# A change to a kernel

A Trainium2 kernel in Tile for eight cores. Each change is traced through the code before it is run; then its result is given, and at the end why.

## The inputs

From the reference program:

~~~python
kernel_name = 'mk_recurrent_d1_jaxref_r4_f74a61'
~~~

The reference program's inputs, by name, type and shape, before any split over the cores:

~~~text
L0_attn_x: bfloat16 [16, 512, 256]
L0_attn_W_down: bfloat16 [256, 128]
L0_attn_b_down: bfloat16 [128]
L0_attn_W_in: bfloat16 [128, 512]
L0_attn_conv_w: bfloat16 [256, 4]
L0_attn_conv_b: bfloat16 [256]
L0_attn_W_x: bfloat16 [256, 64]
L0_attn_W_dt: bfloat16 [32, 256]
L0_attn_b_dt: bfloat16 [256]
L0_attn_A_log: bfloat16 [256, 16]
L0_attn_D_skip: bfloat16 [256]
L0_attn_W_out: bfloat16 [256, 128]
L0_attn_ln_g: bfloat16 [128]
L0_attn_ln_b: bfloat16 [128]
L0_attn_W_up: bfloat16 [128, 256]
L0_attn_b_up: bfloat16 [256]
L0_ffn_gate: bfloat16 [256, 8]
L0_ffn_W1: bfloat16 [8, 256, 512]
L0_ffn_b1: bfloat16 [8, 512]
L0_ffn_W2: bfloat16 [8, 512, 256]
L0_ffn_b2: bfloat16 [8, 256]
~~~

## The kernel

This version passes the check below.

~~~python
from contextlib import ExitStack
from concourse import mybir, bass
from concourse.masks import make_identity
AF = mybir.ActivationFunctionType
Op = mybir.AluOpType
AX = mybir.AxisListType
BF = mybir.dt.bfloat16
F32 = mybir.dt.float32
ET = mybir.EngineType
D = 256
BD = 128
NST = 16
E = 8
H = 512
L = 512
NB = 2
T = NB * L
SEGS = ((0, 0, 512, 4, 512, 0), (1, 0, 384, 4, 384, 0), (1, 384, 128, 16, 130, 2))
UNITS = [(si, ng, d) for si, (_, _, _, gn, _, _) in enumerate(SEGS) for ng in range(NST // gn) for d in range(2)]
NU = len(UNITS)
ESET = "natural_log_exp_and_others"
def input_shard_spec():
    return {"L0_attn_x": (("core_a", "core_b", "hbm"), None, None)}
def kernel(tc, ins, outs):
    nc = tc.nc
    v, s, g, pe, sy = nc.vector, nc.scalar, nc.gpsimd, nc.tensor, nc.sync
    ins = {k: a[tuple(slice(None) for _ in a.shape)] for k, a in ins.items()}
    out = outs[0][:, :, :]
    P = "L0_attn_"
    xbc_d = nc.dram_tensor("xbc_d", (NB, 32, L), BF)
    gt_d = nc.dram_tensor("gt_d", (NB, E, L), BF)
    with ExitStack() as es:
        cp = es.enter_context(tc.sbuf_pool(name="const", bufs=1))
        wk = es.enter_context(tc.sbuf_pool(name="work", bufs=2))
        pp = es.enter_context(tc.psum_pool(name="ps", bufs=1))
        es.enter_context(tc.manual_schedule(engines={ET.PE, ET.Activation, ET.DVE, ET.Pool, ET.SP}))
        def mm(dtype=F32, shape=(128, 512)):
            return pp.tile(list(shape), dtype, name="mm", tag="mm", bufs=4)
        def dep(a, b):
            tc.add_manual_dep(a.ins, b.ins.name, mybir.DependencyInfo(mybir.DependencyClass.Sync, mybir.DependencyReason.DATA), reason="order")
        x_sb = cp.tile([128, 8, D], BF, name="x_sb")
        xsrc = ins[P + "x"].rearrange("b (j p) d -> p (b j) d", p=128)
        w_in = cp.tile([128, 512], BF, name="w_in")
        gate = cp.tile([128, 2, E], BF, name="gate")
        convw = wk.tile([128, 256, 4], BF, name="convw", tag="yz", bufs=1)
        w_down = cp.tile([128, 2, BD], BF, name="w_down")
        vec = cp.tile([128, 11], BF, name="vec")
        w_x = cp.tile([128, 2, 64], BF, name="w_x")
        w_dt = cp.tile([32, 256], BF, name="w_dt")
        alog = cp.tile([128, 2, NST], BF, name="alog")
        w1 = [cp.tile([128, 2, H], BF, name=f"w1_{e}") for e in range(E)]
        w2 = [cp.tile([128, 4, D], BF, name=f"w2_{e}") for e in range(E)]
        b1r = cp.tile([128, E, 128], BF, name="b1r")
        b2r = cp.tile([8, D], BF, name="b2r")
        w_out = cp.tile([128, 2, BD], BF, name="w_out")
        w_up = cp.tile([128, D], BF, name="w_up")
        w1s = ins["L0_ffn_W1"].rearrange("e (k p) h -> p e k h", p=128)
        w2s = ins["L0_ffn_W2"].rearrange("e (k p) d -> p e k d", p=128)
        def ld(o, i):
            sy.dma_start(out=o, in_=i)
        def load_expert(e):
            ld(w1[e][:], w1s[:, e])
            ld(w2[e][:], w2s[:, e])
        es.enter_context(nc.allow_non_contiguous_dma(reason="per-partition vectors"))
        for h in range(4):
            (sy if h % 2 == 0 else s).dma_start(out=x_sb[:, 2 * h:2 * h + 2, :], in_=xsrc[:, 2 * h:2 * h + 2, :])
        s.dma_start(out=w_in[:], in_=ins[P + "W_in"])
        s.dma_start(out=gate[:], in_=ins["L0_ffn_gate"].rearrange("(k p) e -> p k e", p=128))
        ld(w_down[:], ins[P + "W_down"].rearrange("(k p) m -> p k m", p=128))
        ld(vec[:, 0:1], ins[P + "b_down"].unsqueeze(1))
        ld(convw[:].rearrange("p d k -> p (d k)"), ins[P + "conv_w"].flatten().unsqueeze(0).to_broadcast([128, 1024]))
        ld(vec[:, 1:3], ins[P + "conv_b"].rearrange("(k p) -> p k", p=128))
        ld(w_x[:], ins[P + "W_x"].rearrange("(k p) m -> p k m", p=128))
        ld(w_dt[:], ins[P + "W_dt"])
        ld(vec[:, 3:5], ins[P + "b_dt"].rearrange("(k p) -> p k", p=128))
        ld(alog[:], ins[P + "A_log"].rearrange("(k p) n -> p k n", p=128))
        ld(vec[:, 5:7], ins[P + "D_skip"].rearrange("(k p) -> p k", p=128))
        b1v = ins["L0_ffn_b1"].rearrange("e (m h) -> m e h", m=4)
        for r in range(4):
            ld(b1r[32 * r:32 * r + 1], b1v[r:r + 1])
        ld(b2r[:], ins["L0_ffn_b2"])
        load_expert(0)
        load_expert(1)
        ld(vec[:, 7:8], ins[P + "ln_g"].unsqueeze(1))
        ld(vec[:, 8:9], ins[P + "ln_b"].unsqueeze(1))
        ld(vec[:, 9:11], ins[P + "b_up"].rearrange("(k p) -> p k", p=128))
        ld(w_out[:], ins[P + "W_out"].rearrange("(k p) m -> p k m", p=128))
        ld(w_up[:], ins[P + "W_up"])
        ident = cp.tile([128, 128], BF, name="ident")
        make_identity(nc, ident[:])
        ones = cp.tile([128, 512], BF, name="ones")
        eps = cp.tile([128, 1], F32, name="eps")
        mhalf = cp.tile([128, 4], F32, name="mhalf")
        hp = cp.tile([128, NB, 4 + L], BF, name="hp")
        inv128 = cp.tile([128, 128], BF, name="inv128")
        dA = [cp.tile([128, 2080], F32, name=f"dA{i}") for i in range(3)]
        junk = cp.tile([128, 1], F32, name="junk")
        v.memset(eps[:], 1e-5)
        v.memset(ones[:], 1.0)
        v.memset(mhalf[:], -0.5)
        v.memset(hp[:, :, 0:4], 0.0)
        v.memset(inv128[:], 1.0 / BD)
        for t in dA:
            v.memset(t[:, 0:2048].rearrange("p (n t) -> p n t", n=4)[:, :, 0:1], 0.0)
        s.activation(junk[:], eps[:], AF.Sqrt)
        def warm(n):
            w = mm()
            for _ in range(n):
                pe.matmul(w[:], lhsT=ones[:, 0:128], rhs=ones[:], start=True, stop=True)
        st = cp.tile([128, 8, 6], F32, name="st")
        mv = cp.tile([128, 8, 2], F32, name="mv")
        rstd = cp.tile([128, 8], F32, name="rstd")
        sd = cp.tile([128, 8], F32, name="sd")
        xn = wk.tile([128, 8, D], BF, name="xn", tag="hc", bufs=2)
        xnT = cp.tile([128, 2, T], BF, name="xnT")
        xT = wk.tile([128, 2, T], BF, name="xT", tag="hs", bufs=2)
        vecf = cp.tile([128, 11], F32, name="vecf")
        wk4 = cp.tile([128, 4, 256], BF, name="wk4")
        def transposes(src, j2):
            pt = mm(BF, (128, 2, 2, 128))
            for jj in range(2):
                for k in range(2):
                    pe.transpose(pt[:, k, jj, :], src[:, 2 * j2 + jj, 128 * k:128 * k + 128], ident[:])
            return pt
        def evac(eng, dst, j2, pt):
            o, i = dst[:, :, 256 * j2:256 * j2 + 256], pt[:].rearrange("p k j t -> p k (j t)")
            if eng is s:
                s.copy(o, i)
            else:
                v.tensor_copy(out=o, in_=i)
        def stats(*js):
            for j in js:
                v.bn_stats(out=st[:, j, :], in_=x_sb[:, j, :])
        def aggr(b):
            for j in range(4 * b, 4 * b + 4):
                v.bn_aggr(out=mv[:, j, :], in_=st[:, j, :])
        def norm(*js):
            for j in js:
                v.tensor_scalar(out=xn[:, j, :], in0=x_sb[:, j, :], scalar1=mv[:, j, 0:1], scalar2=rstd[:, j:j + 1],
                                op0=Op.subtract, op1=Op.mult)
        xc = cp.tile([128, 2, NB, L], BF, name="xc")
        zs = cp.tile([128, 2, NB, L], BF, name="zs")
        dt = cp.tile([128, 2, NB, L], BF, name="dt")
        dtx = cp.tile([128, 2, NB, L], BF, name="dtx")
        xd = cp.tile([64, NB, L], BF, name="xd")
        def down(b, eng):
            ph = mm()
            for k in range(2):
                pe.matmul(ph[:], lhsT=w_down[:, k, :], rhs=xnT[:, k, L * b:L * b + L], start=(k == 0), stop=(k == 1))
            if eng is s:
                s.activation(hp[:, b, 4:4 + L], ph[:], AF.Identity, bias=vecf[:, 0:1])
            else:
                v.tensor_scalar(out=hp[:, b, 4:4 + L], in0=ph[:], scalar1=vecf[:, 0:1], scalar2=None, op0=Op.add)
        def conv(b, d):
            pc = mm()
            for k in range(4):
                pe.matmul(pc[:], lhsT=wk4[:, k, 128 * d:128 * d + 128], rhs=hp[:, b, 1 + k:1 + k + L], start=(k == 0), stop=(k == 3))
            s.activation(xc[:, d, b, :], pc[:], AF.Silu, bias=vecf[:, 1 + d:2 + d])
        def zproj(b, d):
            pz = mm()
            pe.matmul(pz[:], lhsT=w_in[:, 256 + 128 * d:384 + 128 * d], rhs=hp[:, b, 4:4 + L], start=True, stop=True)
            s.activation(zs[:, d, b, :], pz[:], AF.Silu)
        def xproj(b):
            px = mm(F32, (64, 512))
            for d in range(2):
                pe.matmul(px[:], lhsT=w_x[:, d, :], rhs=xc[:, d, b, :], start=(d == 0), stop=(d == 1))
            v.tensor_copy(out=xd[:, b, :], in_=px[:])
            ld(xbc_d[b], xd[32:64, b, :])
        def dtproj(b):
            for d in range(2):
                pd = mm()
                pe.matmul(pd[:], lhsT=w_dt[:, 128 * d:128 * d + 128], rhs=xd[0:32, b, :], start=True, stop=True)
                s.activation(dt[:, d, b, :], pd[:], AF.Softplus, bias=vecf[:, 3 + d:4 + d])
        def dtxmul(b, d):
            v.tensor_tensor(out=dtx[:, d, b, :], in0=dt[:, d, b, :], in1=xc[:, d, b, :], op=Op.mult)
        cs = cp.tile([128, E], F32, name="cs")
        lgt = cp.tile([128, 8, E], F32, name="lgt")
        t8 = cp.tile([128, 8, E], F32, name="t8")
        u8 = cp.tile([128, 8, E], F32, name="u8")
        mx = cp.tile([128, 8, 8], F32, name="mx")
        sm = cp.tile([128, 8], F32, name="sm")
        gb = cp.tile([128, NB, 4, E], BF, name="gb")
        gbc = [cp.tile([128, E, L], BF, name=f"gbc{b}") for b in range(NB)]
        gT = cp.tile([8, NB, L], BF, name="gT")
        sel8 = cp.tile([8, 2, 128], BF, name="sel8")
        B8 = [128, 8, E]
        def logits(lg_ps, js):
            for j in js:
                for k in range(2):
                    pe.matmul(lg_ps[:, j, :], lhsT=xT[:, k, 128 * j:128 * j + 128], rhs=gate[:, k, :], start=(k == 0), stop=(k == 1))
        def gate1(lg_ps):
            v.tensor_copy(out=cs[:], in_=lg_ps[:, 8, :])
            v.tensor_tensor(out=t8[:], in0=mv[:, :, 0:1].to_broadcast(B8), in1=cs[:].unsqueeze(1).to_broadcast(B8), op=Op.mult)
            v.tensor_tensor(out=lgt[:], in0=lg_ps[:, 0:8, :], in1=t8[:], op=Op.subtract)
            v.tensor_tensor(out=lgt[:], in0=lgt[:], in1=rstd[:].unsqueeze(2).to_broadcast(B8), op=Op.mult)
            for j in range(8):
                v.max(out=mx[:, j, :], in_=lgt[:, j, :])
            v.tensor_tensor(out=t8[:], in0=lgt[:], in1=mx[:, :, 0:1].to_broadcast(B8), op=Op.subtract)
            v.tensor_tensor(out=lgt[:], in0=lgt[:], in1=mx[:, :, 1:2].to_broadcast(B8), op=Op.is_ge)
        def gate_tanh():
            s.activation(t8[:], t8[:], AF.Tanh, scale=0.5)
        def gate2():
            v.tensor_scalar(out=u8[:], in0=t8[:], scalar1=-1.0, scalar2=1.0, op0=Op.mult, op1=Op.add)
            v.reciprocal(out=u8[:], in_=u8[:])
            v.scalar_tensor_tensor(out=t8[:].rearrange("p a b -> p (a b)"), in0=t8[:].rearrange("p a b -> p (a b)"), scalar=1.0,
                                   in1=u8[:].rearrange("p a b -> p (a b)"), op0=Op.add, op1=Op.mult)
            v.reduce_sum(out=sm[:], in_=t8[:], axis=AX.X)
            v.reciprocal(out=sm[:], in_=sm[:])
            v.tensor_tensor(out=t8[:], in0=t8[:], in1=lgt[:], op=Op.mult)
            v.tensor_tensor(out=t8[:], in0=t8[:], in1=sm[:].unsqueeze(2).to_broadcast(B8), op=Op.mult)
            v.reduce_sum(out=sm[:], in_=t8[:], axis=AX.X)
            v.tensor_scalar(out=sm[:], in0=sm[:], scalar1=1e-12, scalar2=None, op0=Op.max)
            v.reciprocal(out=sm[:], in_=sm[:])
            v.tensor_tensor(out=gb[:].rearrange("p b j e -> p (b j) e"), in0=t8[:], in1=sm[:].unsqueeze(2).to_broadcast(B8), op=Op.mult)
        def gate3():
            gt_ps = mm(BF, (8, NB, L))
            for b in range(NB):
                for j in range(4):
                    pe.transpose(gt_ps[:, b, 128 * j:128 * j + 128], gb[:, b, j, :], ident[:])
            v.tensor_copy(out=gT[:], in_=gt_ps[:])
            ld(gt_d[:, :, :].rearrange("b e t -> e b t"), gT[:])
        def gate_pe(e):
            pg = mm()
            pe.matmul(pg[:], lhsT=sel8[:, e, :], rhs=gT[:, 0, :], start=True, stop=True)
            v.tensor_copy(out=gbc[0][:, e, :], in_=pg[:])
        def gate_bc(b, e0, e1):
            ld(gbc[b][:, e0:e1], gt_d[b, e0:e1].unsqueeze(0).to_broadcast([128, e1 - e0, L]))
        Am = cp.tile([128, 2, NST], F32, name="Am")
        diagD = cp.tile([128, 2, 128], BF, name="diagD")
        carry = cp.tile([128, 2, NST], BF, name="carry")
        ypsum = {}
        bcs = {}
        bxs = {}
        hts = {}
        hcs = {}
        def geo(u):
            si, ng, d = UNITS[u]
            b, t0, n, gn, w, pad = SEGS[si]
            return si, ng, d, b, t0, n, gn, w, pad
        def view(t, u):
            _, _, _, _, _, n, gn, w, pad = geo(u)
            return t[:, 0:gn * w].rearrange("p (n t) -> p n t", n=gn)
        def bcload(si, ng, which, i0=0, i1=None):
            b, t0, n, gn, w, pad = SEGS[si]
            i1 = i1 or gn
            key = (si, ng, which)
            if key not in bcs:
                bcs[key] = wk.tile([128, 2048], BF, name="bt" if which == 0 else "ct")
            o = bcs[key][:, 0:gn * n].rearrange("p (n t) -> p n t", n=gn)[:, i0:i1]
            n0 = 16 * which + ng * gn
            ld(o, xbc_d[b, n0 + i0:n0 + i1, t0:t0 + n].unsqueeze(0).to_broadcast([128, i1 - i0, n]))
        def bcview(si, ng, which):
            b, t0, n, gn, w, pad = SEGS[si]
            return bcs[(si, ng, which)][:, 0:gn * n].rearrange("p (n t) -> p n t", n=gn)
        def dazero(u):
            _, _, _, _, _, n, gn, w, pad = geo(u)
            v.memset(view(dA[u % 3], u)[:, :, 0:max(pad, 1)], 0.0)
        def exps(u, i0=0, i1=None):
            si, ng, d, b, t0, n, gn, w, pad = geo(u)
            o = view(dA[u % 3], u)
            c0 = 0 if pad else 1
            for i in range(i0, i1 or gn):
                s.activation(o[:, i, pad + c0:pad + n], dt[:, d, b, t0 + c0:t0 + n], AF.Exp, scale=Am[:, d, ng * gn + i:ng * gn + i + 1])
        def bmul(u, eng, i0=0, i1=None):
            si, ng, d, b, t0, n, gn, w, pad = geo(u)
            i1 = i1 or gn
            if i0 == 0:
                bxs[u] = wk.tile([128, 2080], BF, name="bx", bufs=3)
            eng.tensor_tensor(out=view(bxs[u], u)[:, i0:i1, pad:pad + n],
                              in0=dtx[:, d, b, t0:t0 + n].unsqueeze(1).to_broadcast([128, i1 - i0, n]),
                              in1=bcview(si, ng, 0)[:, i0:i1], op=Op.mult)
        def scan(u, i0=0, i1=None):
            si, ng, d, b, t0, n, gn, w, pad = geo(u)
            i1 = i1 or gn
            if i0 == 0:
                hts[u] = wk.tile([128, 2080], BF, name="ht")
                if pad:
                    v.tensor_copy(out=view(bxs[u], u)[:, :, 0:pad], in_=carry[:, d, :].unsqueeze(2).to_broadcast([128, NST, pad]))
            f = lambda t: t[:, i0 * w:i1 * w]
            v.tensor_tensor_scan(out=f(hts[u]), data0=f(dA[u % 3]), data1=f(bxs[u]), initial=0.0, op0=Op.mult, op1=Op.add)
        def keep(u):
            si, ng, d, b, t0, n, gn, w, pad = geo(u)
            if si == 1:
                v.tensor_copy(out=carry[:, d, ng * gn:ng * gn + gn], in_=view(hts[u], u)[:, :, n - 1])
        def cmul(u, i0=0, i1=None):
            si, ng, d, b, t0, n, gn, w, pad = geo(u)
            i1 = i1 or gn
            if i0 == 0:
                hcs[u] = wk.tile([128, 2048], BF, name="hc", tag="hc", bufs=2)
            o = hcs[u][:, 0:gn * n].rearrange("p (n t) -> p n t", n=gn)
            v.tensor_tensor(out=o[:, i0:i1], in0=view(hts[u], u)[:, i0:i1, pad:pad + n], in1=bcview(si, ng, 1)[:, i0:i1], op=Op.mult)
        def ysum(u, i0=0, i1=None):
            si, ng, d, b, t0, n, gn, w, pad = geo(u)
            i1 = i1 or gn
            if t0 == 0 and ng == 0 and i0 == 0:
                ypsum[(b, d)] = pp.tile([128, L], F32, name=f"y{d}", tag=f"y{d}")
            yp = ypsum[(b, d)][:, t0:t0 + n]
            if ng == 0 and i0 == 0:
                pe.matmul(yp, lhsT=diagD[:, d, :], rhs=xc[:, d, b, t0:t0 + n], start=True, stop=False)
            hv = hcs[u][:, 0:gn * n].rearrange("p (n t) -> p n t", n=gn)
            for i in range(i0, i1):
                pe.matmul(yp, lhsT=ident[:], rhs=hv[:, i, :], start=False, stop=(ng * gn + i == NST - 1))
        oacc = {}
        xgs = {}
        hss = {}
        rel = [None]
        def xgate(f, eng):
            b, e = f // E, f % E
            xgs[f] = wk.tile([128, 2, L], BF, name="xg")
            eng.tensor_tensor(out=xgs[f][:], in0=xnT[:, :, L * b:L * b + L],
                              in1=gbc[b][:, e, :].unsqueeze(1).to_broadcast([128, 2, L]), op=Op.mult)
        def ffn1(f):
            b, e = f // E, f % E
            hs = hss[f] = wk.tile([128, 4, L], BF, name="hs", tag="hs", bufs=2)
            ph = [mm() for _ in range(4)]
            for m in range(4):
                i = pe.matmul(ph[m][:], lhsT=b1r[32 * m:32 * m + 1, e, :], rhs=gbc[b][32 * m:32 * m + 1, e, :], start=True, stop=False)
                if rel[0] is not None:
                    dep(i, rel[0])
            for m in range(4):
                for k in range(2):
                    pe.matmul(ph[m][:], lhsT=w1[e][:, k, 128 * m:128 * m + 128], rhs=xgs[f][:, k, :], start=False, stop=(k == 1))
                rel[0] = s.activation(hs[:, m, :], ph[m][:], AF.Relu)
        def ffn2(f):
            b, e = f // E, f % E
            if e == 0:
                oacc[b] = [pp.tile([128, L], F32, name=f"oacc{dh}", tag=f"oacc{dh}") for dh in range(2)]
                for dh in range(2):
                    pe.matmul(oacc[b][dh][:], lhsT=b2r[:, 128 * dh:128 * dh + 128], rhs=gT[:, b, :], start=True, stop=False)
            for k in range(4):
                for dh in range(2):
                    pe.matmul(oacc[b][dh][:], lhsT=w2[e][:, k, 128 * dh:128 * dh + 128], rhs=hss[f][:, k, :],
                              start=False, stop=(e == E - 1 and k == 3))
        wo_c = cp.tile([128, 2, BD], BF, name="wo_c")
        wom = cp.tile([128, 2], F32, name="wom")
        wup_g = cp.tile([128, D], BF, name="wup_g")
        biasT = cp.tile([128, 2], F32, name="biasT")
        every = cp.tile([128, 8 * 4 * D], BF, name="every")
        def tail_weights():
            g.tensor_scalar(out=wup_g[:], in0=w_up[:], scalar1=vecf[:, 7:8], scalar2=None, op0=Op.mult)
            v.reduce_sum(out=wom[:], in_=w_out[:], axis=AX.X)
            v.tensor_scalar(out=wom[:], in0=wom[:], scalar1=1.0 / BD, scalar2=None, op0=Op.mult)
            for k in range(2):
                v.tensor_scalar(out=wo_c[:, k], in0=w_out[:, k], scalar1=wom[:, k:k + 1], scalar2=None, op0=Op.subtract)
            pb = mm(F32, (128, 2))
            for dh in range(2):
                pe.matmul(pb[:, dh:dh + 1], lhsT=w_up[:, 128 * dh:128 * dh + 128], rhs=vec[:, 8:9], start=True, stop=True)
            v.tensor_tensor(out=biasT[:], in0=pb[:], in1=vecf[:, 9:11], op=Op.add)
        gsT = {}
        tl = {}
        def ffn_end(b):
            gsT[b] = wk.tile([128, 2, L], BF, name="gsT", bufs=1)
            for dh in range(2):
                s.activation(gsT[b][:, dh, :], oacc[b][dh][:], AF.Silu)
            s.preload_act_table_set(ESET)
        def fin_yz(si):
            b, t0, n = SEGS[si][0:3]
            tl[si] = dict(yz=wk.tile([128, 2, L], BF, name="yz", tag="yz", bufs=1))
            for d in range(2):
                v.tensor_tensor(out=tl[si]["yz"][:, d, 0:n], in0=ypsum[(b, d)][:, t0:t0 + n], in1=zs[:, d, b, t0:t0 + n], op=Op.mult)
        def fin_out(si):
            n, t = SEGS[si][2], tl[si]
            pm = mm()
            for d in range(2):
                pe.matmul(pm[:, 0:n], lhsT=wo_c[:, d, :], rhs=t["yz"][:, d, 0:n], start=(d == 0), stop=(d == 1))
            t["mc"] = wk.tile([128, L], BF, name="mc", bufs=1)
            t["sq"] = wk.tile([128, L], BF, name="sq", bufs=1)
            s.activation(t["sq"][:, 0:n], pm[:, 0:n], AF.Square)
            s.copy(t["mc"][:, 0:n], pm[:, 0:n])
        def fin_var(si):
            n, t = SEGS[si][2], tl[si]
            pv = mm()
            pe.matmul(pv[:, 0:n], lhsT=inv128[:], rhs=t["sq"][:, 0:n], start=True, stop=True)
            rs = wk.tile([128, L], F32, name="rs", bufs=1)
            s.activation(rs[:, 0:n], pv[:, 0:n], AF.Ln, bias=eps[:])
            s.activation(rs[:, 0:n], rs[:, 0:n], AF.Exp, scale=-0.5)
            t["mcn"] = wk.tile([128, L], BF, name="mcn", bufs=1)
            v.tensor_tensor(out=t["mcn"][:, 0:n], in0=t["mc"][:, 0:n], in1=rs[:, 0:n], op=Op.mult)
        def fin_up(si):
            (b, t0, n), t = SEGS[si][0:3], tl[si]
            t["pr"] = wk.tile([128, 2, L], BF, name="pr", bufs=1)
            for dh in range(2):
                pu = mm()
                pe.matmul(pu[:, 0:n], lhsT=wup_g[:, 128 * dh:128 * dh + 128], rhs=t["mcn"][:, 0:n], start=True, stop=True)
                v.scalar_tensor_tensor(out=t["pr"][:, dh, 0:n], in0=pu[:, 0:n], scalar=biasT[:, dh:dh + 1],
                                       in1=gsT[b][:, dh, t0:t0 + n], op0=Op.add, op1=Op.mult)
        def fin_tok(si):
            (b, t0, n), t = SEGS[si][0:3], tl[si]
            t["ob"] = wk.tile([128, 4, D], BF, name="ob", bufs=1)
            nj = n // 128
            for j0 in range(0, nj, 2):
                jn = min(2, nj - j0)
                po = mm(F32, (128, 2, D))
                for j in range(j0, j0 + jn):
                    for dh in range(2):
                        c = slice(128 * dh, 128 * dh + 128)
                        pe.matmul(po[:, j - j0, c], lhsT=ident[:], rhs=x_sb[:, 4 * b + t0 // 128 + j, c], start=True, stop=False)
                        pe.matmul(po[:, j - j0, c], lhsT=t["pr"][:, dh, 128 * j:128 * j + 128], rhs=ident[:],
                                  start=False, stop=True)
                s.copy(t["ob"][:, j0:j0 + jn, :], po[:, 0:jn, :])
        def ev_view(si):
            b, t0, n = SEGS[si][0:3]
            f = n // 128 * D
            o = 8 * (t0 // 128 * D)
            return every[:, o:o + 8 * f].rearrange("p (r f) -> p r f", r=8), f
        def exchange(cc, recv, si):
            ev, f = ev_view(si)
            cc.remote_dma_broadcast_einops(ev, tl[si]["ob"][:].rearrange("p j d -> p (j d)")[:, 0:f], remote_sem=recv, repeat="R p f -> S p R f")
            cc.wait_inc(recv, 16, acquire=[ev])
        def store(si):
            b, t0, n = SEGS[si][0:3]
            ev, f = ev_view(si)
            dst = out.rearrange("(r b) t d -> b r t d", b=NB)[b][:, t0:t0 + n, :].rearrange("r (j p) d -> p r j d", p=128)
            if n == 128:
                ld(dst[:, :, 0, :], ev)
            else:
                for r in range(8):
                    ld(dst[:, r], ev[:, r, :].rearrange("p (j d) -> p j d", d=D))
        stats(0)
        warm(4)
        lg_ps = pp.tile([128, 9, E], F32, name="lg", tag="y0")
        stats(1)
        pts = [transposes(x_sb, 0)]
        evac(s, xT, 0, pts[0])
        stats(2, 3)
        pts.append(transposes(x_sb, 1))
        aggr(0)
        s.activation(sd[:, 0:4], mv[:, 0:4, 1], AF.Sqrt, bias=eps[:])
        evac(s, xT, 1, pts[1])
        s.preload_act_table_set("silu_and_others")
        stats(4)
        pts.append(transposes(x_sb, 2))
        pts.append(transposes(x_sb, 3))
        v.reciprocal(out=rstd[:, 0:4], in_=sd[:, 0:4])
        norm(0, 1, 2, 3)
        evac(s, xT, 2, pts[2])
        warm(2)
        g.tensor_copy(out=vecf[:, 0:5], in_=vec[:, 0:5])
        g.tensor_tensor(out=wk4[:], in0=w_in[:, 0:256].unsqueeze(1).to_broadcast([128, 4, 256]),
                        in1=convw[:].rearrange("p d k -> p k d"), op=Op.mult)
        pts.append(transposes(xn, 0))
        evac(s, xnT, 0, pts[4])
        pts.append(transposes(xn, 1))
        evac(v, xnT, 1, pts[5])
        down(0, s)
        evac(s, xT, 3, pts[3])
        stats(5, 6, 7)
        aggr(1)
        v.tensor_scalar(out=sd[:, 4:8], in0=mv[:, 4:8, 1], scalar1=1e-5, scalar2=None, op0=Op.add)
        g.tensor_tensor(out=rstd[:, 4:8], in0=sd[:, 4:8], in1=mhalf[:], op=Op.pow)
        zproj(0, 0)
        logits(lg_ps, range(0, 8))
        for k in range(2):
            pe.matmul(lg_ps[:, 8, :], lhsT=ones[:, 0:128], rhs=gate[:, k, :], start=(k == 0), stop=(k == 1))
        conv(0, 0)
        norm(4, 5, 6, 7)
        conv(0, 1)
        p2, p3 = transposes(xn, 2), transposes(xn, 3)
        evac(v, xnT, 2, p2)
        evac(v, xnT, 3, p3)
        gate1(lg_ps)
        xproj(0)
        for w in range(2):
            for i0 in (0, 2):
                bcload(0, 0, w, i0, i0 + 2)
        gate_tanh()
        down(1, v)
        zproj(0, 1)
        conv(1, 0)
        gate2()
        zproj(1, 0)
        conv(1, 1)
        gate3()
        gate_bc(0, 2, 4)
        dtproj(0)
        g.tensor_copy(out=sel8[:], in_=ident[0:8, 0:2].unsqueeze(2).to_broadcast([8, 2, 128]))
        for e in range(2):
            gate_pe(e)
        xproj(1)
        zproj(1, 1)
        dtxmul(0, 0)
        xgate(0, v)
        dtproj(1)
        bmul(0, v, 0, 2)
        s.preload_act_table_set(ESET)
        s.activation(Am[:], alog[:], AF.Exp)
        g.tensor_scalar(out=Am[:], in0=Am[:], scalar1=-1.0, scalar2=None, op0=Op.mult)
        g.tensor_copy(out=vecf[:, 5:11], in_=vec[:, 5:11])
        for k in range(2):
            g.tensor_scalar(out=diagD[:, k], in0=ident[:], scalar1=vecf[:, 5 + k:6 + k], scalar2=None, op0=Op.mult)
        xgate(1, g)
        load_expert(2)
        bcload(0, 1, 0)
        bcload(0, 1, 1)
        gate_bc(0, 4, 8)
        exps(0)
        dtxmul(0, 1)
        bmul(0, v, 2, 4)
        scan(0, 0, 2)
        scan(0, 2, 4)
        bmul(1, v)
        exps(1)
        dtxmul(1, 0)
        dtxmul(1, 1)
        load_expert(3)
        PAIRS = [(0, k) for k in range(4)] + [(1, k) for k in range(4)] + [(2, 0)]
        dve_us = {0: 5.6, 1: 4.3, 2: 5.7}
        pieces = []
        def mamba(u):
            if u % 2 == 0 and u // 2 + 2 < len(PAIRS):
                bcload(*PAIRS[u // 2 + 2], 0)
            if u + 2 < NU:
                if u + 2 >= 8 and (u + 2 < 11 or u + 2 >= 16):
                    dazero(u + 2)
                exps(u + 2)
                bmul(u + 2, v if u + 2 == 4 else g)
            if u > 0:
                scan(u)
                cmul(u - 1)
                keep(u)
            if u % 2 == 0 and 0 < u // 2 and u // 2 + 1 < len(PAIRS):
                bcload(*PAIRS[u // 2 + 1], 1)
        def ffn(f, ys):
            ffn1(f)
            if f + 2 < 2 * E:
                xgate(f + 2, g)
            for u in ys:
                ysum(u)
            if f > 0:
                ffn2(f - 1)
            if f + 4 < E:
                load_expert(f + 4)
            if f == 1:
                gate_bc(1, 0, 4)
                tail_weights()
            if f == 3:
                gate_bc(1, 4, 8)
        tP, tD = 0.0, 4.0
        u = f = 0
        done = []
        left = []
        while u < 16 or f < 2 * E:
            if f < 2 * E and (tP <= tD or u >= 16):
                ys = [k for k, t in left if t <= tP + 3.0]
                left = [(k, t) for k, t in left if t > tP + 3.0]
                ffn(f, ys)
                tP += 4.7 + 1.05 * len(ys)
                done += ys
                if f == E:
                    ffn_end(0)
                    tP += 0.5
                if pieces:
                    pieces.pop(0)()
                if 7 in ys:
                    pieces = [lambda: fin_yz(0), lambda: fin_out(0), lambda: fin_var(0), lambda: fin_up(0), lambda: fin_tok(0)]
                f += 1
            else:
                mamba(u)
                tD += dve_us[UNITS[u][0]]
                if u > 0:
                    left.append((u - 1, tD))
                u += 1
        for p in pieces:
            p()
        with tc.collective(replica_groups=[list(range(8))], shared_outs=[every[:]], sems=1) as cc:
            exchange(cc, cc.sems[0], 0)
        store(0)
        ffn2(2 * E - 1)
        ffn_end(1)
        cmul(15)
        for k, _ in left:
            ysum(k)
        ysum(15)
        scan(16)
        fin_yz(1)
        fin_out(1)
        fin_var(1)
        cmul(16)
        ysum(16)
        scan(17, 0, 8)
        fin_up(1)
        fin_tok(1)
        with tc.collective(replica_groups=[list(range(8))], shared_outs=[every[:]], sems=2) as cc:
            exchange(cc, cc.sems[0], 1)
            store(1)
            scan(17, 8, 16)
            cmul(17, 0, 8)
            ysum(17, 0, 8)
            cmul(17, 8, 16)
            ysum(17, 8, 16)
            fin_yz(2)
            fin_out(2)
            fin_var(2)
            fin_up(2)
            fin_tok(2)
            exchange(cc, cc.sems[1], 2)
        store(2)
~~~

## The check

Each version is built for the chip and then run in the instruction-level simulator with its race detector on. The run must end, and the outputs must be finite and agree with the reference within bounds. A version can fail by a data race, a semaphore race, a deadlock, NaN or inf, wrong values, a read of memory that it has not written, or a refusal by the build. The simulator fills memory that was never written with NaN and refuses most reads of bytes that still belong to an earlier tile. Tile gives a tile its slot at its first write; tiles of one tag take their slots in the order in which the code first writes them, while other ready work may be reordered; a deadlock over slots is found when the kernel is built.

## Change 1, to the kernel above

~~~diff
--- before.py
+++ after.py
@@ -342,6 +342,7 @@
             v.tensor_scalar(out=wom[:], in0=wom[:], scalar1=1.0 / BD, scalar2=None, op0=Op.mult)
             for k in range(2):
                 v.tensor_scalar(out=wo_c[:, k], in0=w_out[:, k], scalar1=wom[:, k:k + 1], scalar2=None, op0=Op.subtract)
+        def tail_bias():
             pb = mm(F32, (128, 2))
             for dh in range(2):
                 pe.matmul(pb[:, dh:dh + 1], lhsT=w_up[:, 128 * dh:128 * dh + 128], rhs=vec[:, 8:9], start=True, stop=True)
@@ -416,99 +417,91 @@
             else:
                 for r in range(8):
                     ld(dst[:, r], ev[:, r, :].rearrange("p (j d) -> p j d", d=D))
-        stats(0)
         warm(4)
-        lg_ps = pp.tile([128, 9, E], F32, name="lg", tag="y0")
-        stats(1)
+        stats(0, 1)
         pts = [transposes(x_sb, 0)]
-        evac(s, xT, 0, pts[0])
         stats(2, 3)
         pts.append(transposes(x_sb, 1))
+        evac(s, xT, 0, pts[0])
         aggr(0)
         s.activation(sd[:, 0:4], mv[:, 0:4, 1], AF.Sqrt, bias=eps[:])
         evac(s, xT, 1, pts[1])
-        s.preload_act_table_set("silu_and_others")
         stats(4)
+        g.tensor_tensor(out=wk4[:], in0=w_in[:, 0:256].unsqueeze(1).to_broadcast([128, 4, 256]),
+                        in1=convw[:].rearrange("p d k -> p k d"), op=Op.mult)
+        g.tensor_copy(out=vecf[:, 0:5], in_=vec[:, 0:5])
         pts.append(transposes(x_sb, 2))
-        pts.append(transposes(x_sb, 3))
         v.reciprocal(out=rstd[:, 0:4], in_=sd[:, 0:4])
         norm(0, 1, 2, 3)
-        evac(s, xT, 2, pts[2])
-        warm(2)
-        g.tensor_copy(out=vecf[:, 0:5], in_=vec[:, 0:5])
-        g.tensor_tensor(out=wk4[:], in0=w_in[:, 0:256].unsqueeze(1).to_broadcast([128, 4, 256]),
-                        in1=convw[:].rearrange("p d k -> p k d"), op=Op.mult)
+        warm(4)
         pts.append(transposes(xn, 0))
-        evac(s, xnT, 0, pts[4])
+        evac(s, xnT, 0, pts[3])
         pts.append(transposes(xn, 1))
-        evac(v, xnT, 1, pts[5])
+        evac(v, xnT, 1, pts[4])
+        warm(1)
         down(0, s)
-        evac(s, xT, 3, pts[3])
         stats(5, 6, 7)
         aggr(1)
-        v.tensor_scalar(out=sd[:, 4:8], in0=mv[:, 4:8, 1], scalar1=1e-5, scalar2=None, op0=Op.add)
-        g.tensor_tensor(out=rstd[:, 4:8], in0=sd[:, 4:8], in1=mhalf[:], op=Op.pow)
-        zproj(0, 0)
-        logits(lg_ps, range(0, 8))
+        s.activation(sd[:, 4:8], mv[:, 4:8, 1], AF.Sqrt, bias=eps[:])
+        s.preload_act_table_set("silu_and_others")
+        v.reciprocal(out=rstd[:, 4:8], in_=sd[:, 4:8])
+        for j in range(4, 8):
+            g.tensor_scalar(out=xn[:, j, :], in0=x_sb[:, j, :], scalar1=mv[:, j, 0:1], scalar2=rstd[:, j:j + 1],
+                            op0=Op.subtract, op1=Op.mult)
+        lg_ps = pp.tile([128, 9, E], F32, name="lg", tag="y0")
+        logits(lg_ps, range(0, 4))
+        pts.append(transposes(x_sb, 3))
+        evac(v, xT, 2, pts[2])
+        evac(v, xT, 3, pts[5])
+        conv(0, 0)
+        conv(0, 1)
+        logits(lg_ps, range(4, 8))
         for k in range(2):
             pe.matmul(lg_ps[:, 8, :], lhsT=ones[:, 0:128], rhs=gate[:, k, :], start=(k == 0), stop=(k == 1))
-        conv(0, 0)
-        norm(4, 5, 6, 7)
-        conv(0, 1)
-        p2, p3 = transposes(xn, 2), transposes(xn, 3)
-        evac(v, xnT, 2, p2)
-        evac(v, xnT, 3, p3)
         gate1(lg_ps)
         xproj(0)
         for w in range(2):
             for i0 in (0, 2):
                 bcload(0, 0, w, i0, i0 + 2)
         gate_tanh()
-        down(1, v)
-        zproj(0, 1)
-        conv(1, 0)
+        s.preload_act_table_set("softplus")
+        dtproj(0)
+        s.preload_act_table_set(ESET)
+        warm(4)
         gate2()
-        zproj(1, 0)
-        conv(1, 1)
-        gate3()
-        gate_bc(0, 2, 4)
-        dtproj(0)
+        dtxmul(0, 0)
+        dtxmul(0, 1)
         g.tensor_copy(out=sel8[:], in_=ident[0:8, 0:2].unsqueeze(2).to_broadcast([8, 2, 128]))
-        for e in range(2):
-            gate_pe(e)
-        xproj(1)
-        zproj(1, 1)
-        dtxmul(0, 0)
-        xgate(0, v)
-        dtproj(1)
-        bmul(0, v, 0, 2)
-        s.preload_act_table_set(ESET)
         s.activation(Am[:], alog[:], AF.Exp)
         g.tensor_scalar(out=Am[:], in0=Am[:], scalar1=-1.0, scalar2=None, op0=Op.mult)
+        gate3()
+        exps(0)
+        gate_pe(0)
+        bmul(0, v, 0, 2)
+        gate_pe(1)
+        xgate(0, v)
+        gate_bc(0, 2, 4)
+        bmul(0, v, 2, 4)
         g.tensor_copy(out=vecf[:, 5:11], in_=vec[:, 5:11])
         for k in range(2):
             g.tensor_scalar(out=diagD[:, k], in0=ident[:], scalar1=vecf[:, 5 + k:6 + k], scalar2=None, op0=Op.mult)
         xgate(1, g)
-        load_expert(2)
-        bcload(0, 1, 0)
-        bcload(0, 1, 1)
-        gate_bc(0, 4, 8)
-        exps(0)
-        dtxmul(0, 1)
-        bmul(0, v, 2, 4)
+        warm(3)
         scan(0, 0, 2)
         scan(0, 2, 4)
         bmul(1, v)
-        exps(1)
-        dtxmul(1, 0)
-        dtxmul(1, 1)
+        bcload(0, 1, 0)
+        load_expert(2)
+        bcload(0, 1, 1)
+        gate_bc(0, 4, 8)
         load_expert(3)
         PAIRS = [(0, k) for k in range(4)] + [(1, k) for k in range(4)] + [(2, 0)]
         dve_us = {0: 5.6, 1: 4.3, 2: 5.7}
-        pieces = []
         def mamba(u):
             if u % 2 == 0 and u // 2 + 2 < len(PAIRS):
                 bcload(*PAIRS[u // 2 + 2], 0)
+            if u == 0:
+                exps(1)
             if u + 2 < NU:
                 if u + 2 >= 8 and (u + 2 < 11 or u + 2 >= 16):
                     dazero(u + 2)
@@ -520,48 +513,69 @@
                 keep(u)
             if u % 2 == 0 and 0 < u // 2 and u // 2 + 1 < len(PAIRS):
                 bcload(*PAIRS[u // 2 + 1], 1)
+        def b1_norm():
+            p2, p3 = transposes(xn, 2), transposes(xn, 3)
+            evac(s, xnT, 2, p2)
+            evac(s, xnT, 3, p3)
+            down(1, s)
+        def b1_conv():
+            s.preload_act_table_set("silu_and_others")
+            for d in range(2):
+                conv(1, d)
+            for d in range(2):
+                zproj(1, d)
+            s.preload_act_table_set(ESET)
+        def b1_dt():
+            s.preload_act_table_set("softplus")
+            dtproj(1)
+            s.preload_act_table_set(ESET)
+        def b1_dtx():
+            dtxmul(1, 0)
+            dtxmul(1, 1)
+        def b0_silu():
+            s.preload_act_table_set("silu_and_others")
+            for d in range(2):
+                zproj(0, d)
+            ffn_end(0)
+        pieces = {0: [b1_norm], 1: [b1_conv], 2: [lambda: xproj(1)], 3: [b1_dt], 4: [b1_dtx, tail_weights], 5: [tail_bias]}
         def ffn(f, ys):
             ffn1(f)
             if f + 2 < 2 * E:
                 xgate(f + 2, g)
             for u in ys:
                 ysum(u)
+            for p in pieces.get(f, []):
+                p()
             if f > 0:
                 ffn2(f - 1)
+            if f == E:
+                b0_silu()
             if f + 4 < E:
                 load_expert(f + 4)
             if f == 1:
                 gate_bc(1, 0, 4)
-                tail_weights()
             if f == 3:
                 gate_bc(1, 4, 8)
-        tP, tD = 0.0, 4.0
+        tP, tD = 0.0, 4.5
         u = f = 0
-        done = []
         left = []
         while u < 16 or f < 2 * E:
             if f < 2 * E and (tP <= tD or u >= 16):
                 ys = [k for k, t in left if t <= tP + 3.0]
                 left = [(k, t) for k, t in left if t > tP + 3.0]
                 ffn(f, ys)
-                tP += 4.7 + 1.05 * len(ys)
-                done += ys
-                if f == E:
-                    ffn_end(0)
-                    tP += 0.5
-                if pieces:
-                    pieces.pop(0)()
+                tP += 4.7 + 1.05 * len(ys) + (2.0 if f < 4 else 0)
                 if 7 in ys:
-                    pieces = [lambda: fin_yz(0), lambda: fin_out(0), lambda: fin_var(0), lambda: fin_up(0), lambda: fin_tok(0)]
+                    for i, p in enumerate((fin_yz, fin_out, fin_var, fin_up, fin_tok)):
+                        pieces.setdefault(max(f, E) + 1 + i, []).append(lambda p=p: p(0))
                 f += 1
             else:
                 mamba(u)
-                tD += dve_us[UNITS[u][0]]
                 if u > 0:
+                    tD += dve_us[UNITS[u][0]]
                     left.append((u - 1, tD))
                 u += 1
-        for p in pieces:
-            p()
+        assert max(pieces) < 2 * E, pieces.keys()
         with tc.collective(replica_groups=[list(range(8))], shared_outs=[every[:]], sems=1) as cc:
             exchange(cc, cc.sems[0], 0)
         store(0)
~~~

### Trace

1. Hunks in order.
 - `tail_bias` is split out of `tail_weights`; it takes one `mm` tile.
 - The prologue is reordered. `lg_ps` (tag `y0`) moves later, `xn` rows 4 to 7 are written by `g`, `rstd[:, 4:8]` now comes from an `s` Sqrt and a `v` reciprocal, and both `zproj(0, d)` calls leave the prologue.
 - Batch 1's work leaves the prologue too, and `exps(1)` moves into `mamba(0)`.
 - `b1_norm`, `b1_conv`, `b1_dt`, `b1_dtx` and `b0_silu` are new and run from `ffn`, keyed by f.
 - The loop's costs change: tD starts at 4.5, +2.0 is added for f < 4, and u = 0 costs nothing. Segment 0's tail goes into `pieces[max(f, E) + 1 + i]`.

2. Prologue, `mm` slots (bufs=4). Is `pts[2]`, evacuated late by `v`, a trap? Tiles in order: warm, pts0, pts1, pts2, warm, pts3, pts4, warm(1), down. Strict rotation would put `warm(1)` on pts2's slot. The path would then run from pts2's evacuation behind `v.reciprocal(out=rstd[:, 4:8]...)`, to the Sqrt behind down's activation on `s`, to a matmul after `warm(1)`. In the passing code the ninth tile (down) would likewise rotate onto the fifth (pts3), whose `evac(s, xT, 3, pts[3])` follows down's activation. That version builds, so any free slot is taken. At `warm(1)` the first warm tiles are free, so this closes.

3. Indices of `pts`: x_sb 0, 1, 2 are 0 to 2, xn 0 and 1 are 3 and 4, and x_sb 3 is 5. `evac(s, xnT, 0, pts[3])`, `evac(v, xnT, 1, pts[4])` and `evac(v, xT, 3, pts[5])` match. `logits` 0 to 3 read xT columns 0 to 511, written from pts0 and pts1; 4 to 7 come after the two `v` evacuations. Each group starts and stops before the next in the `y0` bank, so no open sum is cleared.

4. `g` normalisation: `x_sb`, `mv`, `rstd` and `xn` are all SBUF, so the Trainium skill's ban on GpSimd touching PSUM is not involved. `exps(0)` follows `Am`'s two writes, and `dtxmul(0, d)` follows `dtproj(0)`. `s.preload_act_table_set("softplus")` uses a set name that the printed lines do not confirm; nothing is guessed from it.

5. Loop by hand, starting at tP = 0, tD = 4.5.
 - ffn(0): tP 6.7. mamba(0): tD 4.5. mamba(1): 10.1, left (0, 10.1).
 - ffn(1): limit 9.7, no ysum; tP 13.4. mamba(2): 15.7.
 - ffn(2): limit 16.4, ysum 0, 1; tP 22.2. mamba(3): 21.3. mamba(4): 26.9.
 - ffn(3): limit 25.2, ysum 2; tP 29.95. mamba(5): 32.5.
 - ffn(4): limit 32.95, ysum 3, 4; tP 36.75. mamba(6): 38.1.
 - ffn(5): ysum 5; tP 42.5. mamba(7): 43.7.
 - ffn(6): limit 45.5, ysum 6; tP 48.25. mamba(8): 48.0, left (7, 48.0). mamba(9): 52.3, left (8, 52.3).
 - ffn(7): limit 51.25, ysum 7; tP 54.0. mamba(10): 56.6, left (9, 56.6).
 - ffn(8): limit 57.0, ysum 8, 9.

6. Tag `hc` (bufs=2): `xn` holds one slot until `b1_norm`. hcs[0] takes the other in mamba(1), and hcs[1] in mamba(2) needs xn's slot. `b1_norm` belongs to ffn(0), emitted before mamba(0). hcs[2] in mamba(3) needs ysum(0), emitted in ffn(2). Later cmul(u) calls find ysum(u−2) already emitted, up to cmul(9) after ysum(7).

7. Batch 1 producers: xproj(1) in ffn(2) precedes the first `bcload(1, 0, 0)` in mamba(4). b1_dt in ffn(3) and b1_dtx in ffn(4) precede exps(8) and bmul(8) in mamba(6). Batch 1's half of `xnT` is written in ffn(0), before xgate(8) in ffn(6). `tail_bias` in ffn(5) precedes fin_up. All are written before they are read.

8. Tail pieces: 7 appears in `ys` at f = 7, so max(7, 8) = 8 and fin_yz is registered at 9, then 10 to 13. The assert sees 13 < 16.

9. Question: what does ysum(8), issued in ffn(8), wait for? UNITS[8] is (si 1, ng 0, d 0), t0 = 0, so `ypsum[(b, d)] = pp.tile([128, L], F32, name=f"y{d}", tag=f"y{d}")` makes a new `y0` tile in a pool of bufs=1. Its slot belongs to ypsum[(0, 0)], whose last reader is fin_yz(0): `in0=ypsum[(b, d)][:, t0:t0 + n], in1=zs[:, d, b, t0:t0 + n]`. The first matmul of ysum(8) must therefore wait for that multiply on `v`.

10. Issuing ysum(8) before fin_yz is not fatal in itself. The passing loop issues ysum 7 and 8 together in ffn(10), with fin_yz after ffn(11). There `zs` of batch 0 was ready from the prologue, so `v` could reach fin_yz without anything behind ysum(8) on PE.

11. In the new version, zs of batch 0 is written only by `b0_silu`: `for d in range(2): zproj(0, d)`. In `ffn` the order is ffn1(8), `for u in ys: ysum(u)`, pieces, ffn2(7), then `if f == E: b0_silu()`. The zproj matmuls stand behind ysum(8) on the tensor queue. `tc.manual_schedule` names ET.PE, so PE should keep code order, and the Trainium skill says MATMULs start and complete in program order.

12. The circle: ysum(8) on PE waits for the `y0` slot; the slot waits for fin_yz(0) on `v`; fin_yz(0) waits for zs[:, 0, 0] from the Silu on `s`; that Silu waits for zproj(0, 0) on PE, behind ysum(8). ysum(9) on `y1` is blocked the same way. Spare `mm` slots do not help, because the block is on `y0`.

13. Are the numbers close? (8, 52.3) against a limit of 57.0 leaves 4.7, so the result does not hang on rounding. These are Python constants, the same at every build.

14. Remaining places: `ffn_end(0)` in b0_silu follows ffn2(7), which closes oacc[0], and the next oacc tile is written by ffn2(8) in ffn(9). The collective and the final segments are unchanged.

15. Weighing: no race, unwritten read or value error was found. The cycle of step 12 is fixed by the code order and should be met when slots are assigned at build. Only a freedom to move zproj ahead of ysum(8) on PE would avoid it, and the manual schedule argues against that. The forecast is a deadlock over the `y0` slot.

Verdict before the run: it deadlocks (chance of passing: 6 in 100).

### Result

The version deadlocked.

~~~text
concourse.bass_interp.DeadlockException: Deadlock detected!
Tile hc_988 (needed by I-989, InstTensorTensor from kernel.py::291) is waiting for a slot of tag 'hc' (without tag= or offset=, a tile's tag is its name) of pool 'work' (bufs=2); all of that tag's slots are held by hc_873, hc_921.
Tile y0_949 (needed by I-950, InstMatmult from kernel.py::299) is waiting for a slot of tag 'y0' (without tag= or offset=, a tile's tag is its name) of pool 'ps' (bufs=1); all of that tag's slots are held by y0_596.
Tile xg_1012 (needed by I-1013, InstTensorTensor from kernel.py::310) is waiting for a slot of tag 'xg' (without tag= or offset=, a tile's tag is its name) of pool 'work' (bufs=2); all of that tag's slots are held by xg_897, xg_947.
Tile ct_1046 (needed by I-1047, InstDMACopy from kernel.py::60) is waiting for a slot of tag 'ct' (without tag= or offset=, a tile's tag is its name) of pool 'work' (bufs=2); all of that tag's slots are held by ct_863, ct_924.
If the tiles on a line above must be live at the same time, raise bufs= for their tag or give some of them another tag.
Core 0, ins I-951, InstMatmult from kernel.py::302 deadlocked waiting for instruction I-950, InstMatmult from kernel.py::299 to start in instruction I-951
Core 0, ins I-952, InstMatmult from kernel.py::302 deadlocked waiting for instruction I-951, InstMatmult from kernel.py::302 to start in instruction I-952
Core 0, ins I-953, InstMatmult from kernel.py::302 deadlocked waiting for instruction I-952, InstMatmult from kernel.py::302 to start in instruction I-953
Core 0, ins I-956, InstMatmult from kernel.py::299 deadlocked waiting for instruction I-954, InstMatmult from kernel.py::302 to start in instruction I-956
Core 0, ins I-957, InstMatmult from kernel.py::302 deadlocked waiting for instruction I-956, InstMatmult from kernel.py::299 to start in instruction I-957
Core 0, ins I-961, InstMatmult from kernel.py::332 deadlocked waiting for instruction I-960, InstMatmult from kernels/tile_own_a
~~~

## Trying a fix

Step 12 found this circle. Tile y0_949, needed by I-950 at line 299, is ysum(8)'s accumulator, and y0_596 is batch 0's. I-956 is ysum(9). The waiting hc_988 is likely cmul(10), which also precedes fin_yz(0) on `v`, so both zproj(0, d) and fin_yz(0) must move earlier.

~~~diff
--- before.py
+++ after.py
@@ -537,5 +537,5 @@
             for d in range(2):
                 zproj(0, d)
-            ffn_end(0)
+            fin_yz(0)
         pieces = {0: [b1_norm], 1: [b1_conv], 2: [lambda: xproj(1)], 3: [b1_dt], 4: [b1_dtx, tail_weights], 5: [tail_bias]}
         def ffn(f, ys):
@@ -543,4 +543,6 @@
             if f + 2 < 2 * E:
                 xgate(f + 2, g)
+            if f == E:
+                b0_silu()
             for u in ys:
                 ysum(u)
@@ -550,5 +552,5 @@
                 ffn2(f - 1)
             if f == E:
-                b0_silu()
+                ffn_end(0)
             if f + 4 < E:
                 load_expert(f + 4)
@@ -567,6 +569,6 @@
                 tP += 4.7 + 1.05 * len(ys) + (2.0 if f < 4 else 0)
                 if 7 in ys:
-                    for i, p in enumerate((fin_yz, fin_out, fin_var, fin_up, fin_tok)):
-                        pieces.setdefault(max(f, E) + 1 + i, []).append(lambda p=p: p(0))
+                    for i, p in enumerate((fin_out, fin_var, fin_up, fin_tok)):
+                        pieces.setdefault(max(f, E) + 2 + i, []).append(lambda p=p: p(0))
                 f += 1
             else:
~~~

Before ysum(8), PE now has zproj(0, d) and `v` has fin_yz(0); ysum(7) was issued in ffn(7). Thus cmul(10) in mamba(11) can wait for ysum(8) safely. Later ysum(10) falls in ffn(9), 11 and 12 in ffn(10), 13 in ffn(11), 14 in ffn(12), each before the cmul that reuses its slot. Both Silu groups share one preload. The remaining pieces keep 10 to 13. A race or value fault previously hidden is the main risk. Chance of passing: 88 in 100.

The patched version passed the check.

The run confirms that both moves together end the deadlock with correct values; it tested neither move alone, and the patched version was not run on a chip. The patch cures the fault. On PE, `ysum(8)` and `ysum(9)` now follow both `zproj(0, d)`, and `fin_yz(0)` precedes `mamba(11)` on `v`. The direct call no longer follows from `if 7 in ys`; it relies on `ysum(7)` having been issued by `ffn(7)`.

## Why change 1 failed

A tag with `bufs=1` gives its slot to the next tile only after the last use of the old one. With ordered queues, neither that use nor its producers may stand behind the new tile's first write. The rule comes from the code and the message.

There are two circles: that of step 12, and one that adds `hc`. `cmul(10)` reuses unit 8's slot, which is free only after `ysum(8)`, and `ysum(8)` waits for `fin_yz(0)`; so `fin_yz(0)` must not follow `cmul(10)` on `v`. In the passing kernel `fin_yz(0)` follows `ffn(11)`, before `mamba(11)`, with `zs` made in the prologue.

On a chip. The build stops while the instructions are being ordered, so no program exists and nothing reaches a chip.

The trace in hindsight. The forecast was right. Steps 9 to 12 decided it: the `y0` slot and the path through zproj are real, and the recounted loop gives `ysum(8)` and `ysum(9)` in `ffn(8)` as stated.

Step 15's sentence "Only a freedom to move zproj ahead of ysum(8) on PE would avoid it" holds for the circle of step 12 alone. Read as a way for the version to build, it is false, because the `cmul(10)` cycle would remain: tD 56.6 is below tP 60.8 after `ffn(8)`, so `mamba(11)` runs before `ffn(9)`, where the change puts `fin_yz(0)`. Step 6 stopped at `cmul(9)` and so missed that cycle.

Step 2's free-slot reading was an inference, and step 4's "softplus" name was left open. The patched version passes with both parts unchanged, which supports them.

To carry over. When a schedule change delays the last use of a tile, or moves forward the first write of the tile that takes its slot, check that neither that use nor anything it waits for stands behind that write. Follow the other tags with few slots past that write, not only up to it.
